# A change to a kernel

A Trainium2 kernel in raw Bass. Each change is traced through the code before it is run; then its result is given, and at the end why.

## The inputs

From the reference program:

~~~python
kernel_name = 'mk_perceiver_d1_seqx_r4_c2b384'
~~~

The reference program's inputs, by name, type and shape:

~~~text
x: float32 [32, 32, 256]
ctx_1024: float32 [32, 257, 256]
L0_xattn_Wq: float32 [256, 256]
L0_xattn_bq: float32 [256]
L0_xattn_Wk: float32 [256, 256]
L0_xattn_bk: float32 [256]
L0_xattn_Wv: float32 [256, 256]
L0_xattn_bv: float32 [256]
L0_attn_Wq: float32 [256, 1024]
L0_attn_Wk: float32 [256, 1024]
L0_attn_Wv: float32 [256, 1024]
L0_attn_Wo: float32 [1024, 256]
L0_attn_W_feat: float32 [64, 128]
L0_ffn_w1: float32 [1024, 256]
L0_ffn_w2: float32 [256, 1024]
~~~

## The kernel

This version passes the check below. Parts that the changes do not touch are left out, as marked.

~~~python
from contextlib import ExitStack
import concourse.bass as bass
import numpy as np
from concourse import mybir
F32 = mybir.dt.float32
F32R = mybir.dt.float32r
BF16 = mybir.dt.bfloat16
ALU = mybir.AluOpType
ACT = mybir.ActivationFunctionType
AX = mybir.AxisListType
P = 128
B, T, D = 32, 32, 256
L = 257
NG = B * T // P
BG = P // T
PT = 2 * T
DC = D // P
H, HD, NF = 16, 64, 128
E = H * HD
HALF_E = E // 2
PAIRS = H // 2
STEPS = 2 * PAIRS
HALF = NG // 2
TOK = HALF * P
VW = HD + 1
HID = 4 * D
HC = HID // P
LN_EPS, DEN_EPS, Q_EPS = 1e-5, 1e-6, 1e-5
ROUND = 12582912.0
CB = 3
LAST = NG - 1
def build(nc, x, ctx, ctxT, xWq, bq, xWk, bk, xWvT, bv, aWq, aWk, aWv, aWo, Wf, w1T, w2T,
          ident_d, mask_d, seq_d, out):
    with ExitStack() as stack:
        def sem(name):
            return stack.enter_context(nc.semaphore(name))
        def bank(name, shape, dt=F32):
            return stack.enter_context(nc.psum_tensor(name, shape, dt))
# ... lines 39 to 41 left out
            def __init__(self, at):
                self.at = at
            def take(self, name, shape, dt=F32):
                t = nc.alloc_sbuf_tensor_at(name, shape, dt, offset=self.at)
                self.at += (int(np.prod(shape[1:])) * size[dt] + 31) // 32 * 32
                return t
# ... lines 48 to 61 left out
        neg_half = keep.take("neg_half", [P, NF], F32R)
# ... lines 63 to 105 left out
        xwq = z.take("xwq", [P, DC, D])
        xwk = z.take("xwk", [P, DC, D])
        xwv = z.take("xwv", [P, DC, D])
        bvb = z.take("bvb", [P, D])
# ... lines 110 to 137 left out
        hq = z3.take("hq", [P, HID], BF16)
        hqT = z3.take("hqT", [P, HC, P], BF16)
        hr_last = z3.take("hr_last", [P, HID])
        hqT_last = z3.take("hqT_last", [P, HC, P], BF16)
        fin = [z3.take(f"fin{i}", [P, D]) for i in range(2)]
        top = max(z.at, z2.at, z3.at)
        assert top <= nc.sbuf_usable_end, (top, nc.sbuf_usable_end)
        b0, b1, b2, b3 = (bank(f"b{i}", [P, 512]) for i in range(4))
        b45 = bank("b45", [P, 2, 512])
        b67 = bank("b67", [P, 2, 512])
        b4, b5, b6, b7 = b45[:, 0, :], b45[:, 1, :], b67[:, 0, :], b67[:, 1, :]
        def last_bank(j):
            return (b2[:], b6)[j % 2]
        def qk_bank(j, m):
            return (b7, b6)[m][:, 0:D] if j < 2 else b7[:, m * D:(m + 1) * D]
        def out_bank(g):
            return b2[:, 0:D] if g == LAST - 1 else b7[:, 0:D]
        def proj_bank(s, t):
            return ((b5, b7), (b4, b6))[s][t] if s < 2 else (b0, b1)[t][:]
        ld_x = [sem(f"ld_x{i}") for i in range(3)]
        ld_cl, cl_mm, cl_cp = sem("ld_cl"), sem("cl_mm"), sem("cl_cp")
        ld_m, ld_bq, ld_bk, ld_ident, ld_bv = (sem(n) for n in ("ld_m", "ld_bq", "ld_bk", "ld_ident", "ld_bv"))
        ld_c, ld_wv, ld_xwv, ld_w1, ld_w2, ld_qk, ld_wo = (
            sem(n) for n in ("ld_consts", "ld_wv", "ld_xwv", "ld_w1", "ld_w2",
                             "ld_qk", "ld_wo"))
# ... lines 163 to 165 left out
        dve_step = sem("dve_step")
        setup_pool, setup_dve = sem("setup_pool"), sem("setup_dve")
        m_mm, m_h, m_l = sem("m_mm"), sem("m_h"), sem("m_l")
        u_mm, u_cp, v1_mm, v1_cp, id_cp = (sem(n) for n in ("u_mm", "u_cp", "v1_mm", "v1_cp", "id_cp"))
# ... lines 170 to 178 left out
        qk_mm, qk_cp = sem("qk_mm"), sem("qk_cp")
        sc_mm, sc_bias, sc_exp = sem("sc_mm"), sem("sc_bias"), sem("sc_exp")
# ... lines 181 to 186 left out
        a_mm = sem("a_mm")
# ... lines 188 to 200 left out
        def _(sp):
            def load_cT(g):
                if g >= CB:
                    sp.wait_ge(sc_mm, g - CB + 1)
                sp.dma_start(cT[g % CB][:], ctxT[:, BG * g:BG * (g + 1), :].rearrange(
                    "(c p) b k -> p c b k", p=P)).then_inc(ld_cT[g % CB], 16)
            def load_cn(g):
                if g >= CB:
                    sp.wait_ge(av_mm, g - CB + 1)
                sp.dma_start(cn[g % CB][:], ctx[BG * g:BG * (g + 1), 0:2 * P, :].rearrange(
                    "b (p c) d -> p b c d", c=2)).then_inc(ld_cn[g % CB], 16)
            def load_pair(p):
                for t, w in enumerate((aWq, aWk)):
                    sp.dma_start(wp_raw[:, t], w.rearrange("(c p) n -> p c n", p=P)[:, :, p * P:(p + 1) * P]
                                 ).then_inc(ld_qk, 16)
            def load_x(n, g0, g1):
                sp.dma_start(res[:, g0:g1, :], x.rearrange("(g p) d -> p g d", p=P)[:, g0:g1, :]).then_inc(ld_x[n], 16)
            def load_weight(dst, w, done):
                sp.dma_start(dst[:], w.rearrange("(c p) d -> p c d", p=P)).then_inc(done, 16)
            load_x(0, 0, 2)
            load_weight(xwk, xWk, ld_m)
            load_weight(xwq, xWq, ld_m)
            load_cT(0)
            load_x(1, 2, 4)
            load_cn(0)
            load_weight(xwv, xWvT, ld_xwv)
            sp.dma_start(bvb[:], bv.rearrange("(a d) -> a d", a=1).broadcast_to([P, D])).then_inc(ld_bv, 16)
            load_cT(1)
            load_x(2, 4, NG)
            load_cn(1)
            load_weight(wv_raw, aWv, ld_wv)
            for g in range(2, 5):
                load_cT(g)
                load_cn(g)
            for g in range(5, NG):
                if g == NG - 2:
                    load_pair(0)
                    sp.dma_start(mask[:], mask_d).then_inc(ld_c, 16)
                    sp.dma_start(feat[0:HD, :], Wf).then_inc(ld_c, 16)
                    sp.dma_start(feat[HD:P, :], Wf).then_inc(ld_c, 16)
                load_cT(g)
                load_cn(g)
            sp.wait_ge(av_cp, NG)
            sp.dma_start(w1_raw[:], w1T.rearrange("(c p) n -> p c n", p=P)).then_inc(ld_w1, 16)
            sp.dma_start(w2_raw[:], w2T.rearrange("(c p) n -> p c n", p=P)).then_inc(ld_w2, 16)
            sp.dma_start(wo[:], aWo.rearrange("(c p) n -> p c n", p=P)).then_inc(ld_wo, 16)
            for p in range(1, PAIRS):
                sp.wait_ge(w_split, p * 4)
                load_pair(p)
            outv = out.rearrange("(g p) d -> g p d", p=P)
            for g in range(NG):
                sp.wait_ge(fin_r, g + 1)
                sp.dma_start(outv[g], fin[g % 2][:]).then_inc(stored[g % 2], 16)
            for s in stored:
                sp.wait_ge(s, 16 * NG // 2)
        @block.gpsimd
        def _(pool):
            nc.gpsimd.memset(ones[:], 1.0).then_inc(setup_pool, 1)
            nc.gpsimd.memset(va[:, :, :, HD:VW], 1.0).then_inc(setup_pool, 1)
            def x_rstd(j):
                pool.wait_ge(ln_var[0], j + 1)
                nc.gpsimd.tensor_tensor(lnr[:, 0, 2 * j:2 * j + 2], lnv[:, 0, 2 * j:2 * j + 2],
                                        mh[:, 0:2], ALU.pow).then_inc(ln_rstd[0], 1)
            def add_bias(g):
                pool.wait_ge(ln_out[0], g + 1)
                if g == 0:
                    pool.wait_ge(ld_bv, 16)
                nc.gpsimd.tensor_tensor(res[:, g, :], res[:, g, :], bvb[:], ALU.add).then_inc(res_b, 1)
            def rstd(n, g):
                pool.wait_ge(ln_var[n], g + 1)
                nc.gpsimd.tensor_tensor(lnr[:, n, g:g + 1], lnv[:, n, g:g + 1], mh[:, 0:1],
                                        ALU.pow).then_inc(ln_rstd[n], 1)
            pool.wait_ge(setup_dve, 1)
            x_rstd(0)
            x_rstd(1)
            pool.wait_ge(ln_out[0], 4)
            pool.wait_ge(ld_xwv, 16)
            nc.gpsimd.tensor_copy(xwv_hi[:], xwv[:]).then_inc(split1, 1)
            pool.wait_ge(split1, 1)
            for c in range(DC):
                nc.gpsimd.tensor_tensor(xwv_lo[:, c], xwv[:, c], xwv_hi[:, c].bitcast(F32),
                                        ALU.subtract).then_inc(split1, 1)
            for g in range(3):
                add_bias(g)
            x_rstd(2)
            def split_pair(p, waits):
                pool.wait_ge(ld_qk, p * 32 + 32)
                for t in range(2):
                    if waits is not None:
                        pool.wait_ge(a_mm, waits + t)
                    nc.gpsimd.tensor_copy(wp_hi[:, t], wp_raw[:, t]).then_inc(w_split, 1)
                    pool.wait_ge(w_split, p * 4 + 2 * t + 1)
                    nc.gpsimd.tensor_tensor(wp_lo[:, t], wp_raw[:, t], wp_hi[:, t].bitcast(F32),
                                            ALU.subtract).then_inc(w_split, 1)
            for g in range(NG):
                rstd(1, g)
                if g == 1:
                    x_rstd(3)
                if g < 4:
                    pool.wait_ge(ln_out[1], g + 1)
                if g == 0:
                    add_bias(3)
                if 2 <= g < 4:
                    add_bias(2 * g)
                    add_bias(2 * g + 1)
                if g == 4:
                    split_pair(0, None)
            def squares_low(s):
                for t in range(2):
                    pool.wait_ge(sq_f, 2 * s + t + 1)
                    pool.wait_ge(sq_h, 2 * s + t + 1)
                    if s >= 2:
                        pool.wait_ge(f_mm, 4 * (s - 2) + 2 * t + 2)
                    nc.gpsimd.tensor_tensor(sq_lo[s % 2][t][:], sq[s % 2][t][:], sq_hi[s % 2][t][:].bitcast(F32),
                                            ALU.subtract).then_inc(sq_l, 1)
            def quantise_w(k):
                n, at = k // 4, slice(512 * (k % 4), 512 * (k % 4 + 1))
                raw = (w1_raw, w2_raw)[n][:].rearrange("p c n -> p (c n)")[:, at]
                dst = (w1q, w2q)[n][:].rearrange("p c n -> p (c n)")[:, at]
                if k == 0:
                    pool.wait_ge(w_half, 2)
                nc.gpsimd.tensor_scalar(dst, raw, wsum[:, 6 + n:7 + n], None, ALU.is_lt).then_inc(w_low, 1)
                pool.wait_ge(w_low, 2 * k + 1)
                nc.gpsimd.tensor_scalar(raw, raw, wsum[:, 4 + n:5 + n], None, ALU.is_gt).then_inc(w_low, 1)
                pool.wait_ge(w_low, 2 * k + 2)
                nc.gpsimd.tensor_tensor(dst, raw, dst, ALU.subtract).then_inc(w_quant, 1)
            def split_wo(k):
                if k == 0:
                    pool.wait_ge(ld_wo, 16)
                at = slice(2 * k, 2 * k + 2)
                nc.gpsimd.tensor_copy(wo_hi[:, at], wo[:, at]).then_inc(wo_split, 1)
                pool.wait_ge(wo_split, 2 * k + 1)
                nc.gpsimd.tensor_tensor(wo_lo[:, at], wo[:, at], wo_hi[:, at].bitcast(F32),
                                        ALU.subtract).then_inc(wo_split, 1)
# ... lines 335 to 344 left out
            def round_a(g):
                pool.wait_ge(a_scale, g + 1)
                if g >= 1:
                    pool.wait_ge(aq_r, g)
                nc.gpsimd.tensor_scalar(xr3[:], xn3[:], qsc[:, 2, g:g + 1], ROUND, ALU.mult, ALU.add).then_inc(ar_r, 1)
            def round_h(g):
                pool.wait_ge(h_scale, g + 1)
                if g >= 1:
                    pool.wait_ge(hq_r, g)
                nc.gpsimd.tensor_scalar(hr[:], hid[g % 2][:], qsc[:, 6, g:g + 1], ROUND, ALU.mult,
                                        ALU.add).then_inc(hr_r, 1)
            def output_scale(k, n, g, ready):
                pool.wait_ge(ready, g + 1)
                nc.gpsimd.tensor_tensor(qsc[:, k + 3, g:g + 1], qsc[:, k + 1, g:g + 1], wsum[:, 2 + n:3 + n],
                                        ALU.mult).then_inc(out_scale[n], 1)
# ... lines 360 to 370 left out
        def _(act):
            def copy(dst, src):
                return nc.scalar.activation(dst, src, ACT.Copy)
            def xT(j):
                act.wait_ge(xT_mm, j + 1)
                if j >= 2:
                    act.wait_ge(qk_mm, 2 * j - 2)
                copy(xT_hi[:, :, (j % 2) * 2 * P:(j % 2 + 1) * 2 * P], b5.rearrange("p (c n) -> p c n", c=DC)
                     ).then_inc(xT_h, 1)
            def qk(j):
                at = (j % 2) * 2 * P
                for m in range(DC):
                    act.wait_ge(qk_mm, 2 * j + m + 1 if j < 2 else 2 * j + 2)
                    if j == 0 and m == 0:
                        act.wait_ge(u_cp, 1)
                    nc.scalar.activation(qkT[j // 2][:, m, at:at + 2 * P], qk_bank(j, m), ACT.Identity,
                                         bias=bqk[:, 2, m:m + 1]).then_inc(qk_cp, 1)
            def exp(g):
                act.wait_ge(sc_bias, g + 1)
                if g >= 2:
                    act.wait_ge(pT_mm, g - 1)
                    act.wait_ge(av_cp, g - 1)
                nc.scalar.activation(prob[g % 2][:, 0:L], b1[:, 0:L], ACT.Exp, bias=sm[:, 2, g:g + 1],
                                     accum_out=sm[:, 3, g:g + 1]).then_inc(sc_exp, 1)
            def pTc(g):
                act.wait_ge(pT_mm, g + 1)
                if g >= 1:
                    act.wait_ge(av_mm, g)
                copy(pT[:], b3[:, 0:2 * P]).then_inc(pT_cp, 1)
            def avT(g):
                act.wait_ge(avT_mm, g + 1)
                if g >= 1:
                    act.wait_ge(wv_mm, g)
                copy(avT_hi[:], b4[:, D:2 * D]).then_inc(avT_h, 1)
            def nT(g):
                act.wait_ge(nT_mm, g + 1)
                copy(nT_hi[:, :, g * P:(g + 1) * P], b3[:, D:2 * D]).then_inc(nT_h, 1)
            def vcopy(g, hh):
                act.wait_ge(v_mm, 2 * g + hh + 1)
                if g == 0:
                    act.wait_ge(setup_pool, 2)
                copy(va[:, g, hh * 8:hh * 8 + 8, 0:HD], (b2[:], b6)[hh].rearrange("p (h d) -> p h d", d=HD)
                     ).then_inc(v_cp, 1)
            def clcopy(j):
                act.wait_ge(cl_mm, j + 1)
                copy(cl[:, 2 * j:2 * j + 2, :], last_bank(j)).then_inc(cl_cp, 1)
            def weight_sum(n, raw, junk_out, load):
                act.wait_ge(load, 16)
                nc.scalar.activation(junk_out, raw, ACT.Abs, accum_out=wsum[:, n:n + 1]).then_inc(w_sum, 1)
            def squares(s, *ts):
                for t in ts or (0, 1):
                    act.wait_ge(a_mm, s * 2 + 1 + t)
                    if s >= 2:
                        act.wait_ge(sq_l, 2 * (s - 2) + t + 1)
                        act.wait_ge(f_mm, 4 * (s - 2) + 2 * t + 2)
                    nc.scalar.activation(sq[s % 2][t][:], proj_bank(s, t), ACT.Square).then_inc(sq_f, 1)
                    nc.scalar.activation(sq_hi[s % 2][t][:], proj_bank(s, t), ACT.Square).then_inc(sq_h, 1)
            def split_wv(hh):
                if hh == 0:
                    act.wait_ge(ld_wv, 16)
                cols = slice(HALF_E * hh, HALF_E * (hh + 1))
                copy(wv_hi[:, :, cols], wv_raw[:, :, cols]).then_inc(wv_h, 1)
            act.dma_start(bqk[:, 0, :], bq).then_inc(ld_bq, 16)
            act.dma_start(bqk[:, 1, :], bk).then_inc(ld_bk, 16)
            act.dma_start(ident[:], ident_d).then_inc(ld_ident, 16)
            last = ctx[:, 2 * P, :].rearrange("(g b) d -> b g d", b=BG)
            for b in range(BG):
                act.dma_start(clc[T * b:T * b + 1], last[b:b + 1]).then_inc(ld_cl, 16)
            act.wait_ge(m_mm, 1)
            copy(m_hi[:], b4.rearrange("p (c d) -> p c d", c=DC)).then_inc(m_h, 1)
            xT(0)
            qk(0)
            for i in range(NG + 1):
                if i == 0:
                    xT(1)
                if 0 <= i - 1:
                    avT(i - 1)
                if 0 <= i - 2:
                    nT(i - 2)
                if i == 2:
                    split_wv(0)
                if i == NG:
                    squares(0, 0)
                if i < NG:
                    exp(i)
                if 0 <= i - 3:
                    vcopy(i - 3, 1)
                if i < 2:
                    clcopy(i)
                if i < NG:
                    pTc(i)
                if i == 0:
                    qk(1)
                if 1 <= i <= 2:
                    clcopy(i + 1)
                if i == 3 or i == 5:
                    qk((i + 1) // 2)
                if 0 <= i - 2:
                    vcopy(i - 2, 0)
                if i == 2:
                    split_wv(1)
                if i == 2 or i == 4:
                    xT((i + 2) // 2)
            nT(LAST)
            vcopy(LAST - 1, 1)
            squares(0, 1)
            vcopy(LAST, 0)
            vcopy(LAST, 1)
            def features(s, *ts):
                if s >= 2:
                    act.wait_ge(s_mm, s - 1)
                for t in ts or (0, 1):
                    for a in range(2):
                        act.wait_ge(f_mm, 4 * s + 2 * t + a + 1)
                        nc.scalar.activation(phi[s % 2][t][a][:], (b2, b3)[a][:], ACT.Exp).then_inc(f_exp, 1)
            for i in range(1, STEPS + 1):
                if i == 1:
# ... lines 488 to 498 left out
            def yTc(g, c):
                if g >= 2:
                    act.wait_ge(o_mm, g - 1)
                act.wait_ge(yT_mm, 2 * g + c + 1)
                copy(yT_hi[g % 2][:, 4 * c:4 * c + 4, :], (b0, b1)[c][:]).then_inc(yT_a, 1)
            def cast_a(g):
                act.wait_ge(ar_r, g + 1)
                if g >= 1:
                    act.wait_ge(aqT_mm, g)
                nc.scalar.activation(aq[:], xr3[:], ACT.Copy, bias=-ROUND).then_inc(aq_r, 1)
            def aqTc(g):
                act.wait_ge(aqT_mm, g + 1)
                if g >= 1:
                    act.wait_ge(h_mm, 2 * g)
                copy(aqT[:], b3[:].bitcast(BF16)[:, 0:D]).then_inc(aqT_cp, 1)
            def gelu(g):
                if g >= 2:
                    act.wait_ge(hr_r, g - 1)
                act.wait_ge(out_scale[0], g + 1)
                for c in range(2):
                    act.wait_ge(h_mm, 2 * g + c + 1)
                    nc.scalar.activation(hid[g % 2][:, 512 * c:512 * c + 512], b45[:, c, :], ACT.Gelu,
                                         scale=qsc[:, 3, g:g + 1]).then_inc(h_act, 1)
            def cast_h(g):
                act.wait_ge(hr_r, g + 1)
                if g >= 1:
                    act.wait_ge(hqT_mm, g)
                nc.scalar.activation(hq[:], hr[:], ACT.Copy, bias=-ROUND).then_inc(hq_r, 1)
            def hqTc(g):
                act.wait_ge(hqT_mm, g + 1)
                if g >= 1:
                    act.wait_ge(f2_mm, g)
                copy(hqT[:], b6.bitcast(BF16)).then_inc(hqT_cp, 1)
            def late_hqTc(g, c):
                act.wait_ge(hT_mm, 2 * (g - LAST + 1) + c + 1)
                if g < LAST:
                    act.wait_ge(f2_mm, g)
                nc.scalar.activation((hqT, hqT_last)[g - LAST + 1][:, 4 * c:4 * c + 4, :],
                                     (b0[:], b1[:], b4)[2 * (g - LAST + 1) + c], ACT.Copy, bias=-ROUND
                                     ).then_inc(hT_a, 1)
# ... lines 539 to 560 left out
        def _(dve):
            count = [0]
            def link(ins):
                count[0] += 1
                ins.then_inc(dve_step, 1)
                dve.wait_ge(dve_step, count[0])
            def mark(ins):
                count[0] += 1
                ins.then_inc(dve_step, 1)
            def settle():
                dve.wait_ge(dve_step, count[0])
            def stats(n, g0, g1):
                for g in range(g0, g1):
                    mark(nc.vector.bn_stats(lns[:, n, g, :], res[:, g, :]))
                settle()
                for g in range(g0, g1):
                    mark(nc.vector.bn_aggr(lnm[:, n, g, :], lns[:, n, g, :]))
                settle()
                nc.vector.tensor_scalar(lnv[:, n, g0:g1], lnm[:, n, g0:g1, 1], LN_EPS, None,
                                        ALU.add).then_inc(ln_var[n], 1)
            def normalise(dst, n, g):
                dve.wait_ge(ln_rstd[n], g // 2 + 1 if n == 0 else g + 1)
                return nc.vector.tensor_scalar(dst, res[:, g, :], lnm[:, n, g, 0:1], lnr[:, n, g:g + 1],
                                               ALU.subtract, ALU.mult)
            def x_norm(g):
                if g >= HALF:
                    dve.wait_ge(xT_mm, (g - HALF) // 2 + 1)
                    dve.wait_ge(t_sum, g - HALF + 1)
                normalise(xn[:, g % HALF, :], 0, g).then_inc(ln_out[0], 1)
            def xT(j):
                dve.wait_ge(xT_h, j + 1)
                if j >= 2:
                    dve.wait_ge(qk_mm, 2 * j - 2)
                at = slice((j % 2) * 2 * P, (j % 2 + 1) * 2 * P)
                nc.vector.tensor_tensor(xT_lo[:, :, at], b5.rearrange("p (c n) -> p c n", c=DC),
                                        xT_hi[:, :, at].bitcast(F32), ALU.subtract).then_inc(xT_l, 1)
            def t_dot(g):
                dve.wait_ge(ln_out[0], g + 1)
                dve.wait_ge(xT_mm, g // 2 + 1)
                nc.vector.tensor_tensor_reduce(xn[:, g % HALF, :], xn[:, g % HALF, :], v1b[:, 0:D], 1.0, 0.0, ALU.mult,
                                               ALU.add, sm[:, 6, g:g + 1]).then_inc(t_sum, 1)
            def t_bias(j):
                t_dot(2 * j)
                t_dot(2 * j + 1)
                dve.wait_ge(t_sum, 2 * j + 2)
                link(nc.vector.tensor_scalar(sm[:, 5, 2 * j:2 * j + 2], sm[:, 6, 2 * j:2 * j + 2],
                                             v1b[:, D:D + 1], None, ALU.add))
            nc.vector.memset(mh[:], -0.5).then_inc(setup_dve, 1)
            nc.vector.memset(neg_half[:].bitcast(F32), -0.5).then_inc(setup_dve, 1)
            dve.wait_ge(ld_x[0], 16)
            stats(0, 0, 2)
            x_norm(0)
            x_norm(1)
            dve.wait_ge(m_h, 1)
            nc.vector.tensor_tensor(m_lo[:], b4.rearrange("p (c d) -> p c d", c=DC), m_hi[:].bitcast(F32),
                                    ALU.subtract).then_inc(m_l, 1)
            xT(0)
            dve.wait_ge(u_mm, 1)
            nc.vector.tensor_copy(bqk[:, 2, :], b2[:, 0:2 * DC].rearrange("p (c t) -> p c t", c=DC)[:, :, 0]
                                  ).then_inc(u_cp, 1)
            dve.wait_ge(ld_x[1], 16)
            stats(0, 2, 4)
            x_norm(2)
            x_norm(3)
            dve.wait_ge(v1_mm, 1)
            nc.vector.tensor_copy(v1b[:], b3[:, 0:D + 2]).then_inc(v1_cp, 1)
            dve.wait_ge(v1_cp, 1)
            t_bias(0)
            def avT(g):
                dve.wait_ge(avT_h, g + 1)
                if g >= 1:
                    dve.wait_ge(wv_mm, g)
                nc.vector.tensor_tensor(avT_lo[:], b4[:, D:2 * D], avT_hi[:].bitcast(F32),
                                        ALU.subtract).then_inc(avT_l, 1)
            def softmax_bias(g):
                dve.wait_ge(sc_mm, g + 1)
                link(nc.vector.tensor_reduce(sm[:, 0, g:g + 1], b1[:, 0:L], AX.X, ALU.max))
                link(nc.vector.tensor_tensor(sm[:, 1, g:g + 1], sm[:, 0, g:g + 1], sm[:, 5, g:g + 1], ALU.add))
                nc.vector.tensor_tensor(sm[:, 2, g:g + 1], sm[:, 5, g:g + 1], sm[:, 1, g:g + 1],
                                        ALU.subtract).then_inc(sc_bias, 1)
            def avc(g):
                dve.wait_ge(av_mm, g + 1)
                if g >= 1:
                    dve.wait_ge(avT_mm, g)
                if g % 2 == 0:
                    dve.wait_ge(cl_cp, g // 2 + 1)
                nc.vector.scalar_tensor_tensor(out=av[:], in0=cl[:, g, :], scalar=prob[g % 2][:, L - 1:L],
                                               in1=b4[:, 0:D], op0=ALU.mult, op1=ALU.add).then_inc(av_cp, 1)
            def x1(g):
                dve.wait_ge(wv_mm, g + 1)
                dve.wait_ge(res_b, g + 1)
                nc.vector.scalar_tensor_tensor(out=res[:, g, :], in0=b0[:, 0:D], scalar=sm[:, 4, g:g + 1],
                                               in1=res[:, g, :], op0=ALU.mult, op1=ALU.add).then_inc(x1_cp, 1)
            def x2_norm(g):
                if g >= 2:
                    dve.wait_ge(nT_mm, g - 1)
                normalise(xn2[g % 2][:], 1, g).then_inc(ln_out[1], 1)
            def nT(g):
                dve.wait_ge(nT_h, g + 1)
                nc.vector.tensor_tensor(nT_lo[:, :, g * P:(g + 1) * P], b3[:, D:2 * D].rearrange("p (c n) -> p c n", c=DC),
                                        nT_hi[:, :, g * P:(g + 1) * P].bitcast(F32), ALU.subtract).then_inc(nT_l, 1)
            def inverse_sum(g):
                dve.wait_ge(sc_exp, g + 1)
                mark(nc.vector.reciprocal(sm[:, 4, g:g + 1], sm[:, 3, g:g + 1]))
            def weight_scales():
                dve.wait_ge(w_bc, 1)
                nc.vector.tensor_scalar(wsum[:, 2:4], b5[:, 508:510], 1.0 / (D * HID), Q_EPS, ALU.mult,
                                        ALU.max).then_inc(w_scale, 1)
                dve.wait_ge(w_scale, 1)
                for at, half in ((4, 0.5), (6, -0.5)):
                    nc.vector.tensor_scalar(wsum[:, at:at + 2], wsum[:, 2:4], half, None, ALU.mult).then_inc(w_half, 1)
            def copies(s, *ts):
                for t in ts or (0, 1):
                    dve.wait_ge(sq_h, 2 * s + t + 1)
                    if s >= 2:
                        dve.wait_ge(f_mm, 4 * (s - 2) + 2 * t + 2)
                    nc.vector.tensor_copy(x_hi[s % 2][t][:], proj_bank(s, t)).then_inc(x_h, 1)
                    dve.wait_ge(x_h, 2 * s + t + 1)
                    nc.vector.tensor_tensor(x_lo[s % 2][t][:], proj_bank(s, t), x_hi[s % 2][t][:].bitcast(F32),
                                            ALU.subtract).then_inc(x_l, 1)
            def split_features():
                link(nc.vector.tensor_copy(feat_hi[:], feat[:]))
                mark(nc.vector.tensor_tensor(feat_lo[:], feat[:], feat_hi[:].bitcast(F32), ALU.subtract))
            def split_wv_low(hh, c):
                dve.wait_ge(wv_h, hh + 1)
                cols = slice(HALF_E * hh, HALF_E * (hh + 1))
                nc.vector.tensor_tensor(wv_lo[:, c, cols], wv_raw[:, c, cols], wv_hi[:, c, cols].bitcast(F32),
                                        ALU.subtract).then_inc(wv_l, 1)
            for i in range(NG + 1):
# ... lines 690 to 701 left out
                if i < NG:
                    inverse_sum(i)
                if 0 <= i - 1:
                    settle()
                    x1(i - 1)
                    dve.wait_ge(x1_cp, i)
                    stats(1, i - 1, i)
                    x2_norm(i - 1)
                if i == 3 or i == 5:
                    t_bias((i + 1) // 2)
                if i < NG:
                    avc(i)
                if i == 0:
                    dve.wait_ge(ld_x[2], 16)
                    stats(0, 4, 6)
                if i == 1:
                    x_norm(4)
                    x_norm(5)
                    stats(0, 6, 8)
                if i == 2:
                    split_wv_low(1, 0)
                    split_wv_low(1, 1)
                if i == 2 or i == 4:
                    xT((i + 2) // 2)
                if i == 3:
                    x_norm(6)
                    x_norm(7)
                if i == 6:
                    nc.vector.tensor_copy(identb[:], ident[:]).then_inc(id_cp, 1)
                    dve.wait_ge(ld_c, 48)
                    split_features()
# ... lines 733 to 735 left out
            def masked(s):
                dve.wait_ge(s_mm, s + 1)
                if s >= 2:
                    dve.wait_ge(n_mm, s - 1)
                nc.vector.tensor_tensor(
                    smk[s % 2][:], b45[:, s % 2, :].rearrange("p (g n) -> p g n", n=PT),
                    mask[:].rearrange("p (a n) -> p a n", a=1).broadcast_to([P, 2 * HALF, PT]),
                    ALU.mult).then_inc(s_mask, 1)
            def outputs(s):
# ... lines 745 to 765 left out
            def yTc(g, c):
                if g >= 2:
                    dve.wait_ge(o_mm, g - 1)
                dve.wait_ge(yT_a, 2 * g + c + 1)
                nc.vector.tensor_tensor(yT_lo[g % 2][:, 4 * c:4 * c + 4, :].rearrange("p c n -> p (c n)"),
                                        (b0, b1)[c][:], yT_hi[g % 2][:, 4 * c:4 * c + 4, :].bitcast(F32).rearrange(
                                            "p c n -> p (c n)"), ALU.subtract).then_inc(yT_d, 1)
# ... lines 773 to 779 left out
            def x2(g):
                dve.wait_ge(o_mm, g + 1)
                nc.vector.tensor_tensor(res[:, g, :], b2[:, 0:D], res[:, g, :], ALU.add).then_inc(x2_cp, 1)
                dve.wait_ge(x2_cp, g + 1)
                stats(2, g, g + 1)
            def scales(k, g, ready):
                link(nc.vector.tensor_scalar(qsc[:, k + 1, g:g + 1], qsc[:, k, g:g + 1], Q_EPS, 1.0 / 127.0,
                                             ALU.max, ALU.mult))
                nc.vector.reciprocal(qsc[:, k + 2, g:g + 1], qsc[:, k + 1, g:g + 1]).then_inc(ready, 1)
# ... lines 789 to 800 left out
            def late_aqTc(g):
                dve.wait_ge(aqT_mm, g + 1)
                dve.wait_ge(h_mm, 2 * g)
                nc.vector.tensor_scalar(aqT[:], b3[:, 0:D].rearrange("p (c n) -> p c n", n=P), -ROUND, None,
                                        ALU.add).then_inc(aqT_cp, 1)
# ... lines 806 to 816 left out
            def late_hqTc():
                dve.wait_ge(hT_mm, 4)
                nc.vector.tensor_scalar(hqT_last[:, HC // 2:HC, :], b5.rearrange("p (c n) -> p c n", n=P), -ROUND, None,
                                        ALU.add).then_inc(hT_d, 1)
            def final(g):
                dve.wait_ge(f2_mm, g + 1)
                dve.wait_ge(out_scale[1], g + 1)
                if g >= 2:
                    dve.wait_ge(stored[g % 2], 16 * (g // 2))
                nc.vector.scalar_tensor_tensor(out=fin[g % 2][:], in0=out_bank(g), scalar=qsc[:, 7, g:g + 1],
                                               in1=res[:, g, :], op0=ALU.mult, op1=ALU.add).then_inc(fin_r, 1)
# ... lines 828 to 846 left out
            late_hqTc()
            final(LAST - 1)
            final(LAST)
        @block.tensor
        def _(pe):
            def three(acc, l_hi, l_lo, r_hi, r_lo, first, last):
                pe.matmul(acc, l_hi, r_lo, start=first, stop=False)
                pe.matmul(acc, l_lo, r_hi, start=False, stop=False)
                return pe.matmul(acc, l_hi, r_hi, start=False, stop=last)
            def warm(n):
                for _ in range(n):
                    pe.matmul(b2[:, D:D + P], ones[:], ones[:], start=True, stop=True)
            pe.wait_ge(setup_pool, 1)
            warm(10)
            pe.wait_ge(ld_m, 32)
            for m in range(DC):
                for c in range(DC):
                    mm = pe.matmul(b4[:, m * D:(m + 1) * D], xwq[:, c, m * P:(m + 1) * P], xwk[:, c, :],
                                   start=(c == 0), stop=(c == DC - 1))
            mm.then_inc(m_mm, 1)
            def bias_u():
                pe.wait_ge(ld_bq, 16)
                for m in range(DC):
                    for c in range(DC):
                        mm = pe.matmul(b2[:, 2 * m:2 * m + 2], xwk[:, c, m * P:(m + 1) * P],
                                       bqk[:, 0, c:c + 1].broadcast_to([P, 2]), start=(c == 0), stop=(c == DC - 1))
                mm.then_inc(u_mm, 1)
            def bias_v1():
                pe.wait_ge(ld_bk, 16)
                pe.wait_ge(ld_bq, 16)
                for c in range(DC):
                    pe.matmul(b3[:, 0:D], bqk[:, 1, c:c + 1].broadcast_to([P, P]), xwq[:, c, :],
                              start=(c == 0), stop=(c == DC - 1))
                for c in range(DC):
                    mm = pe.matmul(b3[:, D:D + 2], bqk[:, 1, c:c + 1].broadcast_to([P, P]),
                                   bqk[:, 0, c:c + 1].broadcast_to([P, 2]), start=(c == 0), stop=(c == DC - 1))
                mm.then_inc(v1_mm, 1)
            def xT(j):
                pe.wait_ge(ln_out[0], 2 * j + 2)
                if j == 0:
                    pe.wait_ge(ld_ident, 16)
                if j >= 1:
                    pe.wait_ge(xT_l, j)
                for k in range(2):
                    for c in range(DC):
                        mm = pe.transpose(b5[:, c * D + k * P:c * D + (k + 1) * P],
                                          xn[:, (2 * j + k) % HALF, c * P:(c + 1) * P], ident[:])
                mm.then_inc(xT_mm, 1)
            def qk(j):
                pe.wait_ge(xT_h, j + 1)
                if j == 0:
                    pe.wait_ge(m_h, 1)
                if j >= 1:
                    pe.wait_ge(qk_cp, 2 * j)
                at = slice((j % 2) * 2 * P, (j % 2 + 1) * 2 * P)
                for m in range(DC):
                    cols = slice(m * P, (m + 1) * P)
                    for c in range(DC):
                        pe.matmul(qk_bank(j, m), m_hi[:, c, cols], xT_hi[:, c, at], start=(c == 0), stop=False)
                    if j == 0 and m == 0:
                        pe.wait_ge(m_l, 1)
                    for c in range(DC):
                        pe.matmul(qk_bank(j, m), m_lo[:, c, cols], xT_hi[:, c, at], start=False, stop=False)
                    if m == 0:
                        pe.wait_ge(xT_l, j + 1)
                    for c in range(DC):
                        mm = pe.matmul(qk_bank(j, m), m_hi[:, c, cols], xT_lo[:, c, at], start=False, stop=(c == DC - 1))
                    mm.then_inc(qk_mm, 1)
            def scores(g):
                if g % 2 == 0:
                    pe.wait_ge(qk_cp, g + 2)
                pe.wait_ge(ld_cT[g % CB], 16 * (g // CB + 1))
                if g >= 1:
# ... lines 920 to 926 left out
            def pTt(g):
                pe.wait_ge(sc_exp, g + 1)
                if g >= 1:
                    pe.wait_ge(pT_cp, g)
                if g >= 2:
                    pe.wait_ge(nT_l, g - 1)
                for c in range(2):
                    mm = pe.transpose(b3[:, c * P:(c + 1) * P], prob[g % 2][:, c:2 * P:2], ident[:])
                mm.then_inc(pT_mm, 1)
            def last_keys(j):
                if j == 0:
                    pe.wait_ge(ld_cl, 16 * BG)
                    pe.wait_ge(u_cp, 1)
                if j == 1:
                    pe.wait_ge(qk_cp, 4)
                if j >= 2:
                    pe.wait_ge(cl_cp, j - 1)
                for b in range(BG):
                    mm = pe.matmul(last_bank(j)[T * b:T * (b + 1), :], ones[T * b:T * b + 1, 0:T],
                                   clc[T * b:T * b + 1, 2 * j:2 * j + 2, :], start=True, stop=True)
                mm.then_inc(cl_mm, 1)
            def avm(g):
                pe.wait_ge(pT_cp, g + 1)
                pe.wait_ge(ld_cn[g % CB], 16 * (g // CB + 1))
                if g >= 1:
                    pe.wait_ge(av_cp, g)
                for c in range(2):
                    for b in range(BG):
                        mm = pe.matmul(b4[T * b:T * (b + 1), 0:D], pT[:, c, T * b:T * (b + 1)],
                                       cn[g % CB][:, b, c, :], start=(c == 0), stop=(c == 1))
                mm.then_inc(av_mm, 1)
            def avTt(g):
                pe.wait_ge(av_cp, g + 1)
                if g >= 1:
                    pe.wait_ge(avT_l, g)
                for c in range(DC):
                    mm = pe.transpose(b4[:, D + c * P:D + (c + 1) * P], av[:, c * P:(c + 1) * P], ident[:])
                mm.then_inc(avT_mm, 1)
            def wv(g):
                pe.wait_ge(avT_h, g + 1)
                if g == 0:
                    pe.wait_ge(split1, 3)
                if g >= 1:
                    pe.wait_ge(x1_cp, g)
                for c in range(DC):
                    pe.matmul(b0[:, 0:D], avT_hi[:, c, :], xwv_hi[:, c, :], start=(c == 0), stop=False)
                    pe.matmul(b0[:, 0:D], avT_hi[:, c, :], xwv_lo[:, c, :], start=False, stop=False)
                pe.wait_ge(avT_l, g + 1)
                for c in range(DC):
                    mm = pe.matmul(b0[:, 0:D], avT_lo[:, c, :], xwv_hi[:, c, :], start=False, stop=(c == DC - 1))
                mm.then_inc(wv_mm, 1)
            def nT(g):
                pe.wait_ge(ln_out[1], g + 1)
                pe.wait_ge(pT_cp, min(g + 2, NG))
                if g >= 1:
                    pe.wait_ge(nT_l, g)
                for c in range(DC):
                    mm = pe.transpose(b3[:, D + c * P:D + (c + 1) * P], xn2[g % 2][:, c * P:(c + 1) * P], ident[:])
                mm.then_inc(nT_mm, 1)
            def values(g, hh):
                pe.wait_ge(nT_h, g + 1)
                if g == 0:
                    pe.wait_ge(wv_h, hh + 1)
                    pe.wait_ge(cl_cp, 3 + hh)
                if g >= 1:
                    pe.wait_ge(v_cp, 2 * g + hh - 1)
                acc, rows, cols = (b2[:], b6)[hh], slice(g * P, (g + 1) * P), slice(512 * hh, 512 * (hh + 1))
                for c in range(DC):
                    pe.matmul(acc, nT_hi[:, c, rows], wv_hi[:, c, cols], start=(c == 0), stop=False)
                if g == 0:
                    pe.wait_ge(wv_l, 2 * hh + 2)
                for c in range(DC):
                    pe.matmul(acc, nT_hi[:, c, rows], wv_lo[:, c, cols], start=False, stop=False)
                pe.wait_ge(nT_l, g + 1)
                for c in range(DC):
                    mm = pe.matmul(acc, nT_lo[:, c, rows], wv_hi[:, c, cols], start=False, stop=(c == DC - 1))
                mm.then_inc(v_mm, 1)
            def project(s, h, ts=(0, 1)):
                for t in ts:
                    if s >= 2 and h == 0:
                        pe.wait_ge(w_split, 2 * s + 2 * t + 2)
                    for c in range(DC):
                        mm = three(proj_bank(s, t), wp_hi[:, t, c, :], wp_lo[:, t, c, :],
                                   nT_hi[:, c, TOK * h:TOK * (h + 1)], nT_lo[:, c, TOK * h:TOK * (h + 1)],
                                   c == 0, c == DC - 1)
                    mm.then_inc(a_mm, 1)
            xT(0)
            bias_u()
            qk(0)
            bias_v1()
            pe.wait_ge(u_cp, 1)
            for i in range(NG + 1):
                if i < NG:
                    scores(i)
                if i == 0:
                    xT(1)
                    last_keys(0)
                if i == NG:
                    pe.wait_ge(w_split, 4)
                    pe.wait_ge(xT_l, 4)
                    project(0, 0, (0,))
                if 0 <= i - 1:
                    avTt(i - 1)
                if 0 <= i - 2:
                    nT(i - 2)
                if i == 1 or i == 2:
                    last_keys(2 * i - 1)
                if 0 <= i - 3:
                    values(i - 3, 1)
                if 0 <= i - 1:
                    wv(i - 1)
                if i == 1:
                    last_keys(2)
                if i == 2 or i == 4:
                    xT((i + 2) // 2)
                if i == 3 or i == 5:
                    qk((i + 1) // 2)
                if i < NG:
                    pTt(i)
                if i == 0:
                    qk(1)
                if 0 <= i - 2:
                    values(i - 2, 0)
                if i < NG:
                    avm(i)
            values(LAST - 1, 1)
            nT(LAST)
            pe.wait_ge(qk_cp, 8)
            project(0, 0, (1,))
            values(LAST, 0)
            values(LAST, 1)
            def exponents(s, t):
                h = s % 2
                pe.wait_ge(x_l, 2 * s + t + 1)
                pe.wait_ge(sq_l, 2 * s + t + 1)
                terms = ((feat_hi, x_hi[h][t]), (feat_lo, x_hi[h][t]), (feat_hi, x_lo[h][t]),
                         (neg_half, sq_hi[h][t]), (neg_half, sq_lo[h][t]))
                for n, (w, v) in enumerate(terms):
                    for a in range(2):
                        if n == 0 and 4 * s + 2 * t + a >= 2:
                            pe.wait_ge(f_exp, 4 * s + 2 * t + a - 1)
                        rows = slice(HD * a, HD * (a + 1))
                        mm = pe.matmul((b2, b3)[a][:], w[rows, :], v[rows, :], start=(n == 0), stop=(n == 4))
                        if n == 4:
                            mm.then_inc(f_mm, 1)
            def attention(s):
                h = s % 2
                pe.wait_ge(f_exp, 4 * s + 4)
                if s >= 2:
                    pe.wait_ge(s_mask, s - 1)
                for a in range(2):
                    for g in range(HALF):
                        for b in range(P // PT):
                            at = slice(g * P + b * PT, g * P + (b + 1) * PT)
                            mm = pe.matmul(b45[PT * b:PT * (b + 1), h, (a * HALF + g) * PT:(a * HALF + g + 1) * PT],
                                           phi[h][1][a][:, at], phi[h][0][a][:, at], start=True, stop=True)
                mm.then_inc(s_mm, 1)
# ... lines 1084 to 1099 left out
            for i in range(2, STEPS):
# ... lines 1101 to 1104 left out
                if i == 4:
                    pe.wait_ge(w_sum, 2)
                    pe.wait_ge(s_mask, 2)
                    pe.matmul(b5[:, 508:510], ones[:], wsum[:, 0:2], start=True, stop=True).then_inc(w_bc, 1)
                exponents(i - 1, 0)
                if i == 2:
# ... lines 1111 to 1117 left out
            def yTt(g, c):
                pe.wait_ge(n_y, 4 * PAIRS - 2 if g < HALF else 4 * PAIRS)
                if g >= 1:
                    pe.wait_ge(yT_d, 2 * g - 1 + c)
                for k in range(4):
                    mm = pe.transpose((b0, b1)[c][:, k * P:(k + 1) * P], y[:, g, (4 * c + k) * P:(4 * c + k + 1) * P],
                                      ident[:])
                mm.then_inc(yT_mm, 1)
# ... lines 1126 to 1167 left out
            def hqTt(g):
                pe.wait_ge(hq_r, g + 1)
                if g >= 1:
                    pe.wait_ge(hqT_cp, g)
                for c in range(HC):
                    mm = pe.transpose(b6.bitcast(BF16)[:, c * P:(c + 1) * P], hq[:, c * P:(c + 1) * P], identb[:])
                mm.then_inc(hqT_mm, 1)
# ... lines 1175 to 1205 left out
            def keep_warm(n):
                pe.wait_ge(hqT_cp, LAST - 1)
                for _ in range(n):
                    pe.matmul(b6[:, 0:P], ones[:], ones[:], start=True, stop=True)
# ... lines 1210 to 1233 left out
def kernel(**inputs):
# ... lines 1235 to 1238 left out
    rows = np.arange(P)
# ... lines 1240 to 1253 left out
    for name, v in data.items():
        v = np.ascontiguousarray(v)
        arrays[f"in_{name}"] = v
        args[name] = nc.dram_tensor(f"in_{name}", v.shape, F32, kind="ExternalInput").ap()
    args["out"] = nc.dram_tensor("out", (B * T, D), F32, kind="ExternalOutput").ap()
# ... lines 1259 to 1262 left out
~~~

## The check

Each version is built for the chip and then run in the instruction-level simulator with its race detector on. The run must end, and the outputs must be finite and agree with the reference within bounds. A version can fail by a data race, a semaphore race, a deadlock, NaN or inf, wrong values, a read of memory that it has not written, or a refusal by the build. The simulator fills memory that was never written with NaN and refuses most reads of bytes that still belong to an earlier tile. The race detector takes semaphore waits and drains, with what follows from them, as order. Queue order serves between TensorE's matmuls and transposes, except in the row-tile case below; on another engine it does not order a compute instruction's write after an earlier compute instruction's read, whatever the distance. It also counts as data races, when nothing orders them, two engines on one PSUM bank and 32-partition quadrant, reads included; two matmuls from different row tiles of one tiling mode into one bank and quadrant; and two Pool instructions in which different Q7 cores both read or both write the same 16 partitions, the cores being counted from each operand's start partition. A wait on an engine's compute instruction covers its earlier compute instructions. Most reads of SBUF or PSUM bytes last written under another tensor's name are refused, padding included.

## Change 1, to the kernel above

~~~diff
--- before.py
+++ after.py
@@ -147,7 +147,7 @@
         b67 = bank("b67", [P, 2, 512])
         b4, b5, b6, b7 = b45[:, 0, :], b45[:, 1, :], b67[:, 0, :], b67[:, 1, :]
         def last_bank(j):
-            return (b2[:], b6)[j % 2]
+            return (b2[:], b0[:], b2[:], b6)[j]
         def qk_bank(j, m):
             return (b7, b6)[m][:, 0:D] if j < 2 else b7[:, m * D:(m + 1) * D]
         def out_bank(g):
@@ -219,17 +219,17 @@
                 sp.dma_start(dst[:], w.rearrange("(c p) d -> p c d", p=P)).then_inc(done, 16)
             load_x(0, 0, 2)
             load_weight(xwk, xWk, ld_m)
-            load_weight(xwq, xWq, ld_m)
             load_cT(0)
             load_x(1, 2, 4)
             load_cn(0)
             load_weight(xwv, xWvT, ld_xwv)
-            sp.dma_start(bvb[:], bv.rearrange("(a d) -> a d", a=1).broadcast_to([P, D])).then_inc(ld_bv, 16)
             load_cT(1)
+            load_cn(1)
             load_x(2, 4, NG)
-            load_cn(1)
+            load_cT(2)
             load_weight(wv_raw, aWv, ld_wv)
-            for g in range(2, 5):
+            load_cn(2)
+            for g in range(3, 5):
                 load_cT(g)
                 load_cn(g)
             for g in range(5, NG):
@@ -274,6 +274,7 @@
             x_rstd(0)
             x_rstd(1)
             pool.wait_ge(ln_out[0], 4)
+            pool.wait_ge(sc_bias, 1)
             pool.wait_ge(ld_xwv, 16)
             nc.gpsimd.tensor_copy(xwv_hi[:], xwv[:]).then_inc(split1, 1)
             pool.wait_ge(split1, 1)
@@ -430,12 +431,14 @@
                     act.wait_ge(ld_wv, 16)
                 cols = slice(HALF_E * hh, HALF_E * (hh + 1))
                 copy(wv_hi[:, :, cols], wv_raw[:, :, cols]).then_inc(wv_h, 1)
+            act.dma_start(xwq[:], xWq.rearrange("(c p) d -> p c d", p=P)).then_inc(ld_m, 16)
             act.dma_start(bqk[:, 0, :], bq).then_inc(ld_bq, 16)
             act.dma_start(bqk[:, 1, :], bk).then_inc(ld_bk, 16)
             act.dma_start(ident[:], ident_d).then_inc(ld_ident, 16)
             last = ctx[:, 2 * P, :].rearrange("(g b) d -> b g d", b=BG)
             for b in range(BG):
                 act.dma_start(clc[T * b:T * b + 1], last[b:b + 1]).then_inc(ld_cl, 16)
+            act.dma_start(bvb[:], bv.rearrange("(a d) -> a d", a=1).broadcast_to([P, D])).then_inc(ld_bv, 16)
             act.wait_ge(m_mm, 1)
             copy(m_hi[:], b4.rearrange("p (c d) -> p c d", c=DC)).then_inc(m_h, 1)
             xT(0)
@@ -455,14 +458,18 @@
                     exp(i)
                 if 0 <= i - 3:
                     vcopy(i - 3, 1)
-                if i < 2:
-                    clcopy(i)
+                if i == 0:
+                    clcopy(0)
+                if i == 1:
+                    clcopy(2)
                 if i < NG:
                     pTc(i)
                 if i == 0:
                     qk(1)
-                if 1 <= i <= 2:
-                    clcopy(i + 1)
+                if i == 0:
+                    clcopy(1)
+                if i == 1:
+                    clcopy(3)
                 if i == 3 or i == 5:
                     qk((i + 1) // 2)
                 if 0 <= i - 2:
@@ -618,14 +625,14 @@
             dve.wait_ge(u_mm, 1)
             nc.vector.tensor_copy(bqk[:, 2, :], b2[:, 0:2 * DC].rearrange("p (c t) -> p c t", c=DC)[:, :, 0]
                                   ).then_inc(u_cp, 1)
-            dve.wait_ge(ld_x[1], 16)
-            stats(0, 2, 4)
-            x_norm(2)
-            x_norm(3)
             dve.wait_ge(v1_mm, 1)
             nc.vector.tensor_copy(v1b[:], b3[:, 0:D + 2]).then_inc(v1_cp, 1)
             dve.wait_ge(v1_cp, 1)
+            dve.wait_ge(ld_x[1], 16)
+            stats(0, 2, 4)
             t_bias(0)
+            x_norm(2)
+            x_norm(3)
             def avT(g):
                 dve.wait_ge(avT_h, g + 1)
                 if g >= 1:
@@ -711,13 +718,12 @@
                     t_bias((i + 1) // 2)
                 if i < NG:
                     avc(i)
-                if i == 0:
+                if i == 1:
                     dve.wait_ge(ld_x[2], 16)
                     stats(0, 4, 6)
-                if i == 1:
+                    stats(0, 6, 8)
                     x_norm(4)
                     x_norm(5)
-                    stats(0, 6, 8)
                 if i == 2:
                     split_wv_low(1, 0)
                     split_wv_low(1, 1)
@@ -937,10 +943,10 @@
                 if j == 0:
                     pe.wait_ge(ld_cl, 16 * BG)
                     pe.wait_ge(u_cp, 1)
-                if j == 1:
+                if j == 2:
+                    pe.wait_ge(cl_cp, 1)
+                if j == 3:
                     pe.wait_ge(qk_cp, 4)
-                if j >= 2:
-                    pe.wait_ge(cl_cp, j - 1)
                 for b in range(BG):
                     mm = pe.matmul(last_bank(j)[T * b:T * (b + 1), :], ones[T * b:T * b + 1, 0:T],
                                    clc[T * b:T * b + 1, 2 * j:2 * j + 2, :], start=True, stop=True)
@@ -966,6 +972,7 @@
                 pe.wait_ge(avT_h, g + 1)
                 if g == 0:
                     pe.wait_ge(split1, 3)
+                    pe.wait_ge(cl_cp, 2)
                 if g >= 1:
                     pe.wait_ge(x1_cp, g)
                 for c in range(DC):
@@ -1001,19 +1008,20 @@
                 for c in range(DC):
                     mm = pe.matmul(acc, nT_lo[:, c, rows], wv_hi[:, c, cols], start=False, stop=(c == DC - 1))
                 mm.then_inc(v_mm, 1)
-            def project(s, h, ts=(0, 1)):
+            def project(s, h, ts=(0, 1), cs=range(DC)):
                 for t in ts:
                     if s >= 2 and h == 0:
                         pe.wait_ge(w_split, 2 * s + 2 * t + 2)
-                    for c in range(DC):
+                    for c in cs:
                         mm = three(proj_bank(s, t), wp_hi[:, t, c, :], wp_lo[:, t, c, :],
                                    nT_hi[:, c, TOK * h:TOK * (h + 1)], nT_lo[:, c, TOK * h:TOK * (h + 1)],
                                    c == 0, c == DC - 1)
-                    mm.then_inc(a_mm, 1)
+                    if DC - 1 in cs:
+                        mm.then_inc(a_mm, 1)
             xT(0)
+            bias_v1()
             bias_u()
             qk(0)
-            bias_v1()
             pe.wait_ge(u_cp, 1)
             for i in range(NG + 1):
                 if i < NG:
@@ -1021,6 +1029,7 @@
                 if i == 0:
                     xT(1)
                     last_keys(0)
+                    last_keys(1)
                 if i == NG:
                     pe.wait_ge(w_split, 4)
                     pe.wait_ge(xT_l, 4)
@@ -1029,14 +1038,14 @@
                     avTt(i - 1)
                 if 0 <= i - 2:
                     nT(i - 2)
-                if i == 1 or i == 2:
-                    last_keys(2 * i - 1)
+                if i == 1:
+                    last_keys(2)
                 if 0 <= i - 3:
                     values(i - 3, 1)
                 if 0 <= i - 1:
                     wv(i - 1)
                 if i == 1:
-                    last_keys(2)
+                    last_keys(3)
                 if i == 2 or i == 4:
                     xT((i + 2) // 2)
                 if i == 3 or i == 5:
@@ -1050,9 +1059,10 @@
                 if i < NG:
                     avm(i)
             values(LAST - 1, 1)
+            pe.wait_ge(qk_cp, 8)
+            project(0, 0, (1,), (0,))
             nT(LAST)
-            pe.wait_ge(qk_cp, 8)
-            project(0, 0, (1,))
+            project(0, 0, (1,), (1,))
             values(LAST, 0)
             values(LAST, 1)
             def exponents(s, t):
~~~

### Trace

1. Inventory in diff order.
 - `last_bank`: j=0..3 now b2, b0, b2, b6 (was b2, b6, b2, b6).
 - SP queue: `xwq` and `bvb` loads removed; cT(1), cn(1), x(4..7), cT(2), wv_raw, cn(2) reordered; the loop starts at 3.
 - Pool: adds `pool.wait_ge(sc_bias, 1)` before the `xwv` split.
 - ACT: issues the `xwq` DMA (ld_m) and the `bvb` DMA (ld_bv).
 - ACT: `clcopy` order is now 0 and 1 at i=0, 2 and 3 at i=1.
 - DVE preamble: v1b copy, then stats(0,2,4), t_bias(0), x_norm(2), x_norm(3).
 - DVE loop: `stats(0, 4, 6)` moves from i==0 to i==1; stats(0,6,8) comes before x_norm(4), x_norm(5).
 - PE: `last_keys` waits change; wv(0) waits cl_cp 2; `project` gains `cs`; bias_v1 comes before bias_u; last_keys calls move; the tail project is split around nT(LAST).

2. Bank b0 for last_keys(1). At i=0 PE issues last_keys(0) into b2 and last_keys(1) into b0. Does anything else use b0 then? Its next user printed is wv(0), which writes `b0[:, 0:D]` at i=1 after `pe.wait_ge(cl_cp, 2)`. ACT copies in the order 0, 1, 2, 3, so cl_cp 2 means clcopy(1) has read b0. The same engine wrote it before. That access is ordered.

3. Banks b2 and b6. last_keys(2) at i=1 waits cl_cp 1, so clcopy(0) has finished reading b2. last_keys(3) writes b6 after qk_cp 4, which covers ACT's qk(0) and qk(1) reads of b6. values(0, hh) waits cl_cp 3+hh, thus 3 for b2 and 4 for b6. The counts match the copy order. At i=0 last_keys(0) still waits u_cp, so DVE's read of b2 columns is past.

4. Loads. ld_m receives 16 from SP (`xwk`) and 16 from ACT (`xwq`), and its printed wait is 32, the full sum, so both have landed in either order. ld_bv has one increment of 16 and one wait. cT(2) and cn(2) are below CB=3, so they need no wait; g=3 waits sc_mm 1 and av_mm 1, as its slot 0 requires.

5. bias_v1 before bias_u. v1 goes to b3 and reads `xwq` and `bqk`, with ld_bk, ld_bq and ld_m waited. DVE waits u_mm first and v1_mm second; PE raises both without needing DVE in between beyond ln_out 2. Does pTt(0) overwrite b3 before the v1b copy? It waits sc_exp 1, which follows sc_bias 1; DVE waits v1_cp 1 before t_bias(0). Ordered.

6. DVE preamble. t_dot(0) and t_dot(1) need ln_out 1 and 2, xT_mm 1, and v1b; all come earlier. x_norm(2) needs ln_rstd[0] 2; x_rstd(1) waits ln_var[0] 2 from stats(0,2,4), already issued. Pool then waits ln_out[0] 4, met by x_norm(3), the fourth normalise.

7. Pool's new wait sc_bias 1. It needs scores(0), which needs qk_cp 2, and DVE's softmax_bias(0), whose call sits in left-out lines. Nothing in that chain of printed lines needs the `xwv` split: split1 3 is waited only in wv(0) at PE's i=1. The wait can be met.

8. The moved stats, by count. ln_var[0] is raised once per `stats(0, ...)` call: 1 from (0,2), 2 from (2,4), 3 from (4,6), 4 from (6,8). Pool order after the split is add_bias(0), add_bias(1), add_bias(2), then `x_rstd(2)`, which is `pool.wait_ge(ln_var[0], 3)`. Only afterwards comes `for g in range(NG): rstd(1, g)`, whose g=0 call is the producer of ln_rstd[1]=1. Who raises ln_var[0] to 3 now, and what must DVE pass first?

9. DVE at i=0: inverse_sum(0), avc(0), no stats, so ln_var[0] stays 2. At i=1: inverse_sum(1), settle, x1(0) (needs wv_mm 1 and res_b 1, both reachable), stats(1,0,1) giving ln_var[1]=1, then `x2_norm(i - 1)`, that is x2_norm(0). This calls `normalise(xn2[0][:], 1, 0)`, which for n=1 executes `dve.wait_ge(ln_rstd[1], 1)`. The block `if i == 1: dve.wait_ge(ld_x[2], 16); stats(0, 4, 6)` stands after it and after avc(1).

10. Closing the loop. DVE waits for ln_rstd[1] 1, from Pool's rstd(1, 0). Pool is stopped one call earlier in x_rstd(2) for ln_var[0] 3. That third increment is in DVE's own stream behind the stopped wait. Could another instruction supply either count? The printed raisers are `stats` for ln_var and x_rstd/rstd for ln_rstd. The unseen DVE head of the loop (690 to 701) is untouched by the diff; the printed code already has one stats call for each pair of groups. In the earlier version stats(0,4,6) ran at i=0, before x2_norm(0), so Pool passed x_rstd(2); the move removes exactly that. The cycle does not depend on timing.

11. Remaining places. At DVE's i=1, x_norm(4) and x_norm(5) would wait ln_rstd[0] 3, again from x_rstd(2), but they are never reached. In the tail, project(0,0,(1,)) is split into c=0 (start) and c=1 (stop, a_mm increment) on b7. nT(LAST) between them writes b3, so its flags leave b7's bits alone: the Trainium skill's PSUM page says clearing reaches only the bank and quadrants written. Reads are columns 0:512 of nT_hi and nT_lo, groups 0 to 3, waited for through values(0..3). qk_cp 8 precedes the first part.

12. Weighing. The b0 reuse, load moves, bias order and split projection all close by named waits. The one fault found is the certain cycle between Pool's x_rstd(2) and DVE's x2_norm(0), met on every schedule at i=1. No data race or build refusal was found ahead of it. The forecast is that the run stops with DVE and Pool waiting on each other.

Verdict before the run: it deadlocks (chance of passing: 3 in 100).

### Result

The version deadlocked.

~~~text
DeadlockException: Deadlock detected!
simulate(): machine quiescent with 8 timeline(s) still parked — deadlock:
  Core 0: DVE waits for PL, PL waits for DVE.
  Core 0: DVE is stuck at I-1376 (TensorScalarPtr, kernel.py:590): ln_rstd1 (Sem151) is 0 and must be >= 1. PL I-273 (TensorTensor, kernel.py:271) would add 1, but comes 1 instruction after I-271, where PL is stuck; 7 more instructions would add to it.
  Core 0: PL is stuck at I-271 (TensorTensor, kernel.py:262): ln_var0 (Sem147) is 2 and must be >= 3. DVE I-1387 (TensorScalarPtr, kernel.py:586) would add 1, but comes 7 instructions after I-1376, where DVE is stuck; 1 more instruction would add to it.
  Core 0: PE is stuck at I-2397 (EventSemaphore, just before kernel.py:969): av_cp (Sem168) is 1 and must be >= 2. DVE I-1379 (TensorScalarPtr, kernel.py:654) would add 1, but comes 2 instructions after I-1376, where DVE is stuck; 6 more instructions would add to it.
  Core 0: SP is stuck at I-190 (DMACopy, kernel.py:210): av_mm (Sem167) is 2 and must be >= 3. PE I-2445 (Matmult, kernel.py:961) would add 1, but comes 36 instructions after I-2397, where PE is stuck; 5 more instructions would add to it.
  Core 0: ACT is stuck at I-686 (EventSemaphore, just before kernel.py:374): avT_mm (Sem169) is 1 and must be >= 2. PE I-2399 (Matmult, kernel.py:969) would add 1, but comes 2 instructions after I-2397, where PE is stuck; 6 more instructions would add to it.
~~~

## Trying a fix

Step 10 found it: DVE parks in x2_norm(0) on ln_rstd1, 0 of 1; Pool parks in x_rstd(2) on ln_var0, 2 of 3. A repair must raise ln_rstd[1] before Pool waits for that third count. Moving x_rstd(2) behind rstd(1, 0) keeps the deferred statistics.

~~~diff
--- before.py
+++ after.py
@@ -284,5 +284,4 @@
             for g in range(3):
                 add_bias(g)
-            x_rstd(2)
             def split_pair(p, waits):
                 pool.wait_ge(ld_qk, p * 32 + 32)
@@ -296,6 +295,6 @@
             for g in range(NG):
                 rstd(1, g)
-                if g == 1:
-                    x_rstd(3)
+                if g < 2:
+                    x_rstd(g + 2)
                 if g < 4:
                     pool.wait_ge(ln_out[1], g + 1)
~~~

Pool now raises ln_rstd[1] to 1 first. DVE passes x2_norm(0) and avc(1), raises ln_var[0] to 3 and 4, and x_norm(4) gets ln_rstd[0] 3 from Pool. x_rstd(3) follows rstd(1, 1), whose input comes at i=2, and serves x_norm(6) at i=3. res_b keeps its order. The counts close; the remaining risk is a fault after i=1 in the reordered loads or the left-out lines, which the deadlock hid. Chance of passing: 89 in 100.

The patched version passed the check.

The run confirms that the cycle is gone and that the code after i=1, reordered loads and split projection included, passes; no chip ran it. The patch cures the fault and keeps the change whole. It delays no wait that could have been met sooner: in the changed DVE order ln_var[0] reaches 3 only after ln_var[1] has reached 1. "A repair must raise ln_rstd[1] before Pool waits" is too strong: `stats(0, 4, 6)` put before `x2_norm(i - 1)` on DVE would also break the cycle.

## Why change 1 failed

The rule comes from the code: each engine executes its waits in its own order, so two waits whose remaining producers stand behind each other never end. In the kernel before the change, `stats(0, 4, 6)` ran at `i == 0`, ahead of `x2_norm(0)`, and that protected the same Pool order.

A chip would hang too (not run): the Trainium skill's page on debugging hangs names unsatisfiable semaphore waits as a cause.

The trace in hindsight. The forecast was right, and steps 8 to 10 decided it. Step 7 rested partly on left-out lines for the `softmax_bias` call, and said so; the result settles it, since Pool is parked at `x_rstd(2)`, past `sc_bias` and the `xwv` split. Step 10 also touched the unseen loop head, and the message's remaining producers agree with it. The tail split of `project` in step 11 was never reached in the failing run, but the patched version leaves it unchanged and passed.

To carry over. When a producer is moved later on one engine, find each engine waiting for its count and list what that engine does after the wait; if the moved producer now stands behind a wait that needs one of those, directly or through other engines, and nothing else can supply either count, the engines deadlock.
